# A change to a kernel

A Trainium2 kernel in raw Bass for eight cores. Each change is traced through the code before it is run; then its result is given, and at the end why.

## The inputs

From the reference program:

~~~python
kernel_name = 'mk_sandwich_d2_jaxref_1024_d2db8f'
~~~

The reference program's inputs, by name, type and shape, before any split over the cores:

~~~text
L0_attn_X: float32 [16, 2048, 1024]
L0_attn_Wq: float32 [1024, 1024]
L0_attn_bq: float32 [1024]
L0_attn_Wk: float32 [1024, 1024]
L0_attn_bk: float32 [1024]
L0_attn_Wv: float32 [1024, 1024]
L0_attn_bv: float32 [1024]
L0_ffn_W_r: float32 [1024, 1024]
L0_ffn_W_k: float32 [1024, 1024]
L0_ffn_W_v: float32 [1024, 1024]
L0_ffn_mu_r: float32 [1024]
L0_ffn_mu_k: float32 [1024]
L1_attn_Wq: float32 [1024, 1024]
L1_attn_Wk: float32 [1024, 1024]
L1_attn_Wv: float32 [1024, 1024]
L1_attn_Wpost: float32 [1024, 1024]
L1_ffn_w_gate: int32 [3072, 1024]
L1_ffn_w_up: int32 [3072, 1024]
L1_ffn_w_down: int32 [1024, 3072]
~~~

## The kernel

This version passes the check below. Parts that the changes do not touch are left out, as marked.

~~~python
import numpy as np
import concourse.bass as bass
import concourse.mybir as mybir
from concourse.bass_utils import run_bass_kernel_spmd
F32 = mybir.dt.float32
BF16 = mybir.dt.bfloat16
I32 = mybir.dt.int32
AF = mybir.ActivationFunctionType
ALU = mybir.AluOpType
AX = mybir.AxisListType
NSEQ = 2
S = 2048
D = 1024
DC = 8
NT = 16
NG = 4
TG = 512
HC = 24
NK = 3
NW = 3
# ... lines 21 to 26 left out
U = 0.22
LIGHT = 0.6 * 8 * U
M_ORDER = [(dc, half) for q in range(2) for half in range(2) for dc in range(4 * q, 4 * q + 4)]
# ... lines 30 to 32 left out
    def wait_ge(self, sem, n):
        if n > self.top.get(sem.name, 0):
            self.eng.wait_ge(sem, n)
            self.top[sem.name] = n
# ... lines 37 to 42 left out
class Sems:
    def __init__(self, nc):
        one = nc.alloc_semaphore
# ... lines 46 to 49 left out
        self.xa_in, self.xt_in = some("xa_in", 3), some("xt_in", 4)
        self.x1_out, self.x2_out = some("x1_out", 4), some("x2_out", 4)
# ... lines 52 to 57 left out
        self.z_in, self.out = some("z_in", 2), some("out", 2)
        self.const = one("const")
        self.a_agg, self.a_fac = one("a_agg"), one("a_fac")
        self.o_agg, self.o_fac = one("o_agg"), one("o_fac")
        self.b_agg, self.b_fac = one("b_agg"), one("b_fac")
        self.f_agg, self.f_fac = one("f_agg"), one("f_fac")
        self.c_agg, self.c_fac, self.c_kept = one("c_agg"), one("c_fac"), one("c_kept")
        self.p_agg, self.p_fac = one("p_agg"), one("p_fac")
# ... lines 66 to 71 stand in the diff
        self.m, self.m_act, self.m_dve = one("m"), one("m_act"), one("m_dve")
        self.bqk, self.mb, self.uw = one("bqk"), one("mb"), one("uw")
        self.g, self.g_ev, self.w0, self.cq = one("g"), one("g_ev"), one("w0"), one("cq")
        self.s, self.c4, self.e, self.em, self.rs = one("s"), one("c4"), one("e"), one("em"), one("rs")
        self.o_kept, self.x1 = one("o_kept"), one("x1")
        self.carry, self.mixk, self.mixr = one("carry"), one("mixk"), one("mixr")
# ... lines 78 to 88 left out
        self.gelu, self.wp, self.wp_ev = one("gelu"), one("wp"), one("wp_ev")
        self.p_kept, self.x3, self.h3 = one("p_kept"), one("x3"), one("h3")
        self.gate, self.tanh3, self.gate_ev = one("gate"), one("tanh3"), one("gate_ev")
        self.up, self.hh, self.dn, self.dn_ev = one("up"), one("hh"), one("dn"), one("dn_ev")
# ... lines 93 to 95 left out
class Mem:
    def __init__(self, nc):
# ... lines 98 to 115 left out
        self.xa = [sb(f"r_xa{i}", D, F32) for i in range(3)]
        self.xt = [sb(f"r_xt{i}", D, F32) for i in range(4)]
# ... lines 118 to 123 left out
        self.mm = sb("a_m", DC * D, BF16)
# ... lines 125 to 157 left out
        late = [sb(f"b_t{i}", D, BF16) for i in range(5, 9)]
# ... lines 159 to 163 left out
        self.hx3 = self.hx[:].rearrange("p (c s) -> p c s", s=528)
# ... lines 165 to 174 left out
        self.b_n = norm("b_pre")
# ... lines 176 to 205 left out
        self.h3 = sb("c_h3", DC * TG, BF16)
# ... lines 207 to 209 left out
        self.wg = [sb(f"c_wg{i}", D, BF16) for i in range(NW)]
        self.wu = [sb(f"c_wu{i}", D, BF16) for i in range(NW)]
# ... lines 212 to 214 left out
        self.hh = sb("c_hh", HC * TG, BF16)
        self.cth = [sb(f"c_th{i}", TG, F32) for i in range(2)]
# ... lines 217 to 228 left out
        self.ab = [ps[:, 2048 + b * 512: 2560 + b * 512] for b in range(2)]
# ... lines 230 to 232 left out
def place(t, k):
    j = k % RING
    return lambda a, n=1: t[:, j * 18 + a: j * 18 + a + n]
def stats(v, nc, sems, c, src):
    nc.vector.bn_stats(c(0, 6), src[:, 0:512])
    sems.t_parts.on(nc.vector.bn_stats(c(6, 6), src[:, 512:1024]))
    v.wait_ge(sems.t_parts.sem, sems.t_parts.n)
    return nc.vector.bn_aggr(c(12, 2), c(0, 12))
def root(g, nc, M, sems, c, var, eps, by=None):
    sems.t_var.on(nc.gpsimd.tensor_scalar(c(14), var, eps, 1.0, op0=ALU.add, op1=ALU.mult))
    g.wait_ge(sems.t_var.sem, sems.t_var.n)
    ins = nc.gpsimd.tensor_tensor(c(15), c(14), M.mhalf[:, 0:1], op=ALU.pow)
# ... lines 245 to 247 left out
        ins = nc.gpsimd.tensor_tensor(c(15), c(15), by, op=ALU.mult)
# ... lines 249 to 253 left out
def shifted(g, nc, M, sems, c, T, first=False):
    out = M.shift[:, T:T + 1] if first else c(16)
    ins = nc.gpsimd.tensor_scalar(out, c(12), c(15), -1.0, op0=ALU.mult, op1=ALU.mult)
# ... lines 257 to 259 left out
        ins = nc.gpsimd.tensor_tensor(M.shift[:, T:T + 1], M.shift[:, T:T + 1], c(16), op=ALU.add)
    return ins
def n_v1(T, h=1):
# ... lines 263 to 267 left out
def n_qk(G, is_q, p, h=1):
# ... lines 269 to 271 left out
def n_k_dve(G, is_q, p, h=1):
# ... lines 273 to 277 left out
def t2_free(w, P, sems, who):
    if who is None:
        return
# ... lines 281 to 287 stand in the diff
        w.wait_ge(sems.ka, n_keys(*who[1:]))
    elif who[0] == "q2":
        w.wait_ge(sems.nrm, n_nrm(*who[1:]))
    else:
        G, is_q, p = who[1:]
# ... lines 293 to 312 left out
        G, is_q, p = who[1:]
# ... lines 314 to 317 left out
def ab_free(w, sems, who):
# ... lines 319 to 338 left out
    else:
        w.wait_ge(sems.hh, who[1] + 1)
def ot_free(w, sems, who):
    if who is not None and who[0] == "again":
        w.wait_ge(sems.x3, who[1] + 1)
    elif who is not None:
        w.wait_ge(sems.z, who[1] + 1)
def o_free(w, sems, k):
    if k >= 27:
        w.wait_ge(sems.x2, k - 3 - 24 + 1)
    elif k >= 3:
# ... lines 350 to 357 stand in the diff
def h2_of(M, G):
    return M.h2[1 if G in (4, 6) else 0]
def att_rows(M, T):
    return lambda a: M.sm[:, (T % 4) * 8 + a: (T % 4) * 8 + a + 1]
class Order:
    def __init__(self):
        self.steps, self.at = [], set()
        self.now, self.due, self.n, self.inside = 0.0, [], 0, False
    def put(self, *step):
        self.at.add(step)
        self.steps.append(step)
    def after(self, us, go):
        self.n += 1
        self.due.append((self.now + us, self.n, go))
        self.due.sort(key=lambda d: d[:2])
    def tick(self, us):
        self.now += us
        if not self.inside:
            self.inside = True
            while self.due and self.due[0][0] <= self.now:
                self.due.pop(0)[2]()
            self.inside = False
    def until(self, *step):
        while step not in self.at:
            self.due.pop(0)[2]()
# ... lines 383 to 385 left out
class Plan(Order):
    def __init__(self):
        super().__init__()
        self.xa_in, self.xt_in = set(), set()
        self.turn_n, self.turn_at, self.h_out, self.h_outs = {}, [], {}, [0, 0]
# ... lines 391 to 394 left out
        self.ab, self.ab_had, self.n_ab = {}, [None] * 2, 0
        self.ot, self.ot_had, self.n_ot = {}, [None] * 3, 0
        self.sum_due, self.n_att, self.late_t2 = None, 0, False
        self.layer0()
# ... lines 399 to 410 stand in the diff
        if n >= 64 or n in self.xt_in:
            return
        if n >= 4:
            self.until(*(("x1_out", n - 4) if n - 4 < 32 else ("x2_out", n - 36)))
        if n >= 32:
            self.until("x1_out", n - 32)
        self.xt_in.add(n)
        self.put("xt", n)
# ... lines 419 to 429 left out
        at = k if k < 5 else k - 5
# ... lines 431 to 437 left out
    def take_ab(self, *who, bank=None):
        if bank is None:
            bank = self.n_ab % 2
            self.n_ab += 1
        self.ab[who] = bank, self.ab_had[bank]
        self.ab_had[bank] = who
    def turn_ab(self, *who):
        self.take_ab(*who, bank=self.n_ab % 2)
    def take_ot(self, *who):
        n = self.n_ot
        self.n_ot += 1
        had = self.ot_had[n % 3]
        if had is not None:
# ... lines 451 to 457 stand in the diff
            self.turn_at.append((kind, T))
            if n >= 2:
# ... lines 460 to 489 stand in the diff
        self.tick(8 * U)
    def w_col(self, G):
        if G >= 2:
            self.until("o_root", 4 * (G - 2) + 3)
        self.put("w", G)
        self.tick(1.0)
# ... lines 496 to 502 left out
    def layer0(self):
        self.put("open")
        for T in range(3):
            self.load_xa(T)
        self.put("l0_load")
        for T in range(3):
            self.prep(T)
        for T in range(3):
# ... lines 511 to 516 left out
        for T in range(3):
            self.after(0.6 + 1.3 * T, lambda T=T: self.put("v0_bias", T))
        for T in range(3, 8):
# ... lines 520 to 534 left out
        for T in range(2):
# ... lines 536 to 539 left out
        for T in range(32):
            self.tile(T)
            if 16 <= T < 24:
                for c in range(2):
                    self.put("load", "fk" if T < 20 else "fv", 2 * (T % 4) + c)
# ... lines 545 to 581 stand in the diff
                self.until("x1", T - 3)
            self.put("v0", T)
# ... lines 584 to 606 stand in the diff
        for c in range(DC):
            self.after(c * gap, lambda c=c: piece(c))
    def k_half(self, oc):
        self.until("mix", "k", 0, 7)
# ... lines 611 to 622 left out
    def f_tile(self, T):
        G = T // 4
# ... lines 625 to 639 left out
        self.tick(8 * U)
    def f_post(self, T):
        def add():
            self.put("x2", T)
# ... lines 644 to 657 stand in the diff
        self.put("v1", T, 0)
        self.tick(8 * U)
        self.put("v1", T, 1)
        self.tick(8 * U)
# ... lines 662 to 682 left out
        for ti in range(4):
# ... lines 684 to 692 left out
    def middle(self):
        self.put("middle")
        halves = [h for g in range(4) for h in ((self.q_first, g), (self.q_second, g))]
        for G in range(8):
# ... lines 697 to 703 left out
                break
            self.mix("r", G + 1, 2.3)
# ... lines 706 to 714 stand in the diff
                half, g = halves[G - 1]
                half(g)
        self.put("wp_load")
        self.after(20.0, lambda: self.h2_in(4))
# ... lines 719 to 721 left out
        for J in range(NK):
# ... lines 723 to 732 left out
        for T in range(4 * G, 4 * G + 4):
# ... lines 734 to 759 left out
    def beside(self):
# ... lines 761 to 767 left out
        for G in (4, 5, 6):
            for _ in self.projections(G):
# ... lines 770 to 777 left out
                while self.n_att * (72 - free) < 64 * (n - free):
                    self.go(1)
    def go(self, n):
        for _ in range(n):
            next(self.att)
# ... lines 783 to 805 stand in the diff
            cur = [n, n + 1] if n < 64 * NT else []
            for m in cur:
                self.until("total", m // NT // 8 // NG)
# ... lines 809 to 815 left out
            yield
    def load_x2(self, T):
        if T >= 3:
            self.until("h3", T - 3)
        self.put("x2_in", T)
# ... lines 821 to 827 stand in the diff
        def store():
            self.put("x3_out", T)
# ... lines 830 to 850 stand in the diff
                self.put("p_stat", T)
                self.after(3.8, add)
# ... lines 853 to 867 stand in the diff
            if G == 0 and hc % 3 == 1 and hc < 18:
# ... lines 869 to 929 stand in the diff
        yield from self.gate_up(0)
    def last(self):
        for G in range(1, 10):
# ... lines 933 to 946 left out
def pe_program(nc, M, sems, P):
    pe = Waits(nc.tensor)
    mm, S_ = nc.tensor.matmul, sems
    def chunk(out, w, oc, act, width):
        for dc in range(DC):
# ... lines 952 to 954 left out
    def rows(out, act, at, width, w, half, n=DC):
        for dc in range(n):
# ... lines 957 to 961 left out
        for dc in range(DC):
# ... lines 963 to 967 left out
    for step, *k in P.steps:
        if step == "flip":
            kind, T = k
# ... lines 971 to 1008 left out
        elif step == "m":
            n, = k
            dc, half = M_ORDER[n]
# ... lines 1012 to 1186 left out
        elif step == "score":
            n, = k
            J, tc = divmod(n, NT)
# ... lines 1190 to 1194 left out
            bank = M.pair[n % 2]
# ... lines 1196 to 1200 left out
        elif step == "weigh":
            n, = k
            J, tc = divmod(n, NT)
# ... lines 1204 to 1216 left out
        elif step == "a_flip":
# ... lines 1218 to 1220 left out
            pe.wait_ge(S_.gelu, n + 1)
# ... lines 1222 to 1225 left out
        elif step == "h3_flip":
# ... lines 1227 to 1229 left out
            pe.wait_ge(S_.h3, T + 1)
# ... lines 1231 to 1234 left out
        elif step == "wp":
# ... lines 1236 to 1240 left out
            rows(M.ab[b], M.aa, T % 4 * 128, TG, M.wp, half).then_inc(S_.wp, 1)
        elif step == "gate":
            n, = k
            pe.wait_ge(S_.w_in[n % NW], 32 * (n // NW + 1))
# ... lines 1245 to 1258 stand in the diff
            T, half, part = k
            b, who = P.ab["down", T, half]
            if part == 0:
                ab_free(pe, S_, who)
                pe.wait_ge(S_.hh, HC * (T // 4) + HC)
# ... lines 1264 to 1271 left out
def act_program(nc, M, sems, P):
    act = Waits(nc.scalar)
    do, S_ = nc.scalar.activation, sems
    for step, *k in P.steps:
        if step == "turn":
            kind, T = k
            n = P.turn_n[kind, T]
            fac, t = {"a": (S_.a_fac, M.a_n), "b": (S_.b_fac, M.b_n), "c": (S_.c_fac, M.c_n)}[kind]
# ... lines 1280 to 1295 stand in the diff
            c = place(t, T)
# ... lines 1297 to 1303 stand in the diff
                s, i = divmod(T, NT)
# ... lines 1305 to 1313 stand in the diff
        elif step == "m":
            n, = k
            dc, half = M_ORDER[n]
# ... lines 1317 to 1398 left out
        elif step == "score":
            n, = k
            J, tc = divmod(n, NT)
# ... lines 1402 to 1405 left out
            act.wait_ge(S_.negm, J // 8 // NG + 1)
            do(M.pt[n % 4][:], M.pair[n % 2], AF.Exp, bias=M.negm[:, at:at + 1]).then_inc(S_.exp, 1)
        elif step == "gelu":
            G, = k
            act.wait_ge(S_.fin, 8 * G + 8)
            for ti in range(4):
                a = M.ar[:, ti * D:(ti + 1) * D]
                do(a, a, AF.Gelu).then_inc(S_.gelu, 1)
        elif step == "gate":
# ... lines 1415 to 1417 left out
                act.wait_ge(S_.nrm, 64)
                for i in range(3):
                    act.wait_ge(S_.v_out[i], 16 * ((31 - i) // 3 + 1))
# ... lines 1421 to 1427 stand in the diff
    for step, *k in P.steps:
        if step == "a_stat":
            T, = k
            v.wait_ge(S_.xa_in[T % 3], 16 * (T // 3 + 1))
            if T >= RING:
                v.wait_ge(S_.normed, P.turn_n["a", T - RING] + 1)
            stats(v, nc, S_, place(M.a_n, T), M.xa[T % 3]).then_inc(S_.a_agg, 1)
        elif step == "o_stat":
            T, = k
            v.wait_ge(S_.v0_bias, T + 1)
            if T >= RING:
                v.wait_ge(S_.o_kept, T - RING + 1)
                v.wait_ge(S_.x1, T - RING + 1)
            o = M.vp[T] if T < 8 else M.o[(T - 8) % 3]
# ... lines 1442 to 1451 stand in the diff
            if T >= RING:
                v.wait_ge(S_.c_kept, T - RING + 1)
            stats(v, nc, S_, place(M.c_n, T), M.xt[(32 + T) % 4]).then_inc(S_.c_agg, 1)
        elif step == "p_stat":
# ... lines 1456 to 1460 left out
            stats(v, nc, S_, place(M.p_n3, T), M.ot[P.ot["again", T][0]]).then_inc(S_.p_agg, 1)
        elif step == "x3_stat":
            T, = k
            v.wait_ge(S_.x3, T + 1)
            if T >= RING:
                v.wait_ge(S_.h3, T - RING + 1)
            stats(v, nc, S_, place(M.x3_n, T), M.cx[T % 3]).then_inc(S_.x3_agg, 1)
        elif step == "d_stat":
            T, = k
            v.wait_ge(S_.dn_ev, 2 * T + 2)
# ... lines 1471 to 1488 stand in the diff
            v.wait_ge(S_.small_in, 48)
            if T >= 8:
                o_free(v, S_, T - 8)
            o = M.vp[T] if T < 8 else M.o[(T - 8) % 3]
            e.tensor_tensor(o[:], M.pair[T % 3 if T < 8 else 2], M.bvb[:], op=ALU.add).then_inc(S_.v0_bias, 1)
        elif step == "bqk":
# ... lines 1495 to 1498 left out
            e.tensor_reduce(M.bbs[:, 1:2], M.bpr[:], axis=AX.X, op=ALU.add).then_inc(S_.bqk, 1)
        elif step == "m":
            n, = k
            dc, half = M_ORDER[n]
# ... lines 1503 to 1544 left out
        elif step == "x1":
# ... lines 1546 to 1549 left out
            e.scalar_tensor_tensor(x[:], o[:], c(15), x[:], op0=ALU.mult, op1=ALU.add).then_inc(S_.x1, 1)
        elif step == "x2":
# ... lines 1552 to 1555 left out
            e.scalar_tensor_tensor(x[:], o[:], c(15), x[:], op0=ALU.mult, op1=ALU.add).then_inc(S_.x2, 1)
        elif step == "middle":
            v.wait_ge(S_.s, 32)
            v.wait_ge(S_.e, 32)
# ... lines 1560 to 1567 stand in the diff
            elif which == "r":
                v.wait_ge(S_.s, 28)
                if G:
                    v.wait_ge(S_.r, 4 * G)
            base, dst = (8, M.xk) if which == "k" else (0, M.xr)
            h1, hp = M.hx[:, c * 528 + 16: c * 528 + 528], M.hx[:, c * 528 + 15: c * 528 + 527]
            n = P.mix_n[which, G, c]
            if n >= 2:
                was, G_was, c_was = P.mix_at[n - 2]
                v.wait_ge(S_.mixk if was == "k" else S_.mixr, 8 * G_was + c_was + 1)
# ... lines 1578 to 1580 left out
            e.scalar_tensor_tensor(dst[:, c * TG:(c + 1) * TG], d[:], M.mu[:, base + c: base + c + 1], hp,
                                   op0=ALU.mult, op1=ALU.add).then_inc(S_.mixk if which == "k" else S_.mixr, 1)
        elif step == "kh":
# ... lines 1584 to 1586 left out
            e.tensor_tensor(M.ka[:, oc * TG:(oc + 1) * TG], t[:, 0:TG], t[:, 0:TG], op=ALU.mult).then_inc(S_.ka, 1)
# ... lines 1588 to 1660 left out
        elif step == "fin":
            J, = k
# ... lines 1663 to 1716 left out
        elif step == "h3":
# ... lines 1718 to 1727 left out
            e.tensor_scalar(M.ht[T % 2][:], M.cx[T % 3][:], c(15), c(17), op0=ALU.mult,
                            op1=ALU.add).then_inc(S_.h3, 1)
        elif step == "down":
            T, half, part = k
            if part == 2:
# ... lines 1733 to 1735 left out
                e.tensor_copy(M.ot[at][:, half * 512:(half + 1) * 512],
                              M.ab[P.ab["down", T, half][0]]).then_inc(S_.dn_ev, 1)
        elif step == "d_norm":
# ... lines 1739 to 1741 left out
            e.tensor_scalar(o[:], o[:], c(15), M.shift[:, T:T + 1], op0=ALU.mult, op1=ALU.add).then_inc(S_.d_norm, 1)
        elif step == "z":
            T, = k
            z, o = M.cz[T % 2], M.ot[P.ot["down", T][0]]
            v.wait_ge(S_.d_norm, T + 1)
            v.wait_ge(S_.z_in[T % 2], 16 * (T // 2 + 1))
            e.tensor_tensor(z[:], z[:], o[:], op=ALU.add).then_inc(S_.z, 1)
# ... lines 1749 to 1755 stand in the diff
            G, hc = divmod(n, HC)
            if n == 0:
                v.wait_ge(S_.t2_out[4], P.outs[4])
                for i in range(3):
                    v.wait_ge(S_.v_out[i], 16 * ((31 - i) // 3 + 1))
            v.wait_ge(S_.up, n + 1)
# ... lines 1762 to 1768 stand in the diff
    e, S_, step_done = nc.gpsimd, sems, sems.t_pool
    step_done.on(e.memset(M.ident[:], 0.0))
# ... lines 1771 to 1789 left out
    for step, *k in P.steps:
# ... lines 1791 to 1859 left out
        elif step == "l0_load":
            wk = lambda h: (M.wkT[:].rearrange("p (c d) -> p c d", d=D)[:, :, h * 512:(h + 1) * 512],
                            W["l0_wkT"].rearrange("(c p) d -> p c d", p=128)[:, :, h * 512:(h + 1) * 512])
            wq = lambda h: (M.wqT[:].rearrange("p (c d) -> p c d", d=D)[:, :, h * 512:(h + 1) * 512],
# ... lines 1864 to 1868 left out
            for h in range(2):
                dst, src = wk(h)
                e.dma_start(out=dst, in_=src).then_inc(S_.l0_wk[h], 16)
                dst, src = wq(h)
                e.dma_start(out=dst, in_=src).then_inc(S_.l0_wq[h], 16)
        elif step == "load":
# ... lines 1875 to 1882 left out
            src = W[{"fk": "f0_wkT", "fv": "f0_wvT", "fr": "f0_wrT", "wv": "l1_wv", "wq": "l1_wq", "wk": "l1_wk"}[nm]]
            e.dma_start(out=M.w[nm][:, c * D:(c + 1) * D], in_=src[c * 128:(c + 1) * 128, :]).then_inc(S_.w[nm], 16)
        elif step == "cast":
            n, = k
            nm, hc = ("wg", "wu")[n % 2], n // 2 * 2
# ... lines 1888 to 1895 left out
        elif step == "wp_load":
            g.wait_ge(S_.r, 32)
            e.dma_start(out=M.wp[:].rearrange("p (c d) -> p c d", d=D),
                        in_=W["l1_wp"].rearrange("(c p) d -> p c d", p=128)).then_inc(S_.wp_in, 16)
        elif step == "wd_load":
# ... lines 1901 to 1903 left out
            g.wait_ge(S_.up, 3 * c + 1)
            wd, at = (M.wd[0], c * 4 * D) if c < 2 else (M.wd[1], (c - 2) * 4 * D)
            e.dma_start(out=wd[:, at:at + 4 * D],
                        in_=W["f1_wd"][:, c * 4 * D:(c + 1) * 4 * D]).then_inc(S_.wd_in, 16)
def sp_program(nc, M, sems, P, W, SCR):
    sp = Waits(nc.sync)
    go, S_ = nc.sync.dma_start, sems
    tile = lambda of, T: of[T // NT, (T % NT) * 128:(T % NT + 1) * 128, :]
    for step, *k in P.steps:
        if step == "open":
            go(out=M.mu[:], in_=W["f0_mu"]).then_inc(S_.small_in, 16)
        elif step == "l0_load":
            go(out=M.bqk[:], in_=W["l0_bqk"]).then_inc(S_.small_in, 16)
            go(out=M.bvb[:], in_=W["l0_bvb"]).then_inc(S_.small_in, 16)
# ... lines 1918 to 1928 stand in the diff
                sp.wait_ge(S_.x1_out[n % 4], 16 * ((n - 4) // 4 + 1))
            elif n >= 36:
                sp.wait_ge(S_.x2_out[n % 4], 16 * ((n - 36) // 4 + 1))
            if n >= 32:
                sp.wait_ge(S_.x1_out[n % 4], 16 * ((n - 32) // 4 + 1))
            go(out=M.xt[n % 4][:], in_=tile(W["x"] if n < 32 else SCR["x1"], n % 32)).then_inc(S_.xt_in[n % 4], 16)
# ... lines 1935 to 1940 stand in the diff
            sp.wait_ge(S_.e, 32)
        elif step == "x2_out":
            T, = k
            sp.wait_ge(S_.x2, T + 1)
# ... lines 1945 to 1958 stand in the diff
                sp.wait_ge(S_.qk, n_qk(G - 1 if G < 4 else G - 2, False, 3))
            go(out=h2_of(M, G)[:].rearrange("p (t e) -> p t e", e=D),
               in_=SCR["h"][4 * G: 4 * G + 4].rearrange("t p e -> p t e")).then_inc(S_.h2_in, 16)
        elif step in ("v1", "nv"):
            T, h = k
            if h:
                s, i = divmod(T, NT)
                sp.wait_ge(S_.v1_ev, n_v1(T))
                go(out=SCR["v"][s].rearrange("c p (t e) -> p c t e", e=2 * VW)[:, :, i, :],
                   in_=M.vs[T % 3][:].rearrange("p (c e) -> p c e", e=2 * VW)).then_inc(S_.v_out[T % 3], 16)
        elif step in ("qk", "nqk"):
            G, is_q, p, h = k
            if h:
                s, gi = divmod(G, NG)
                if is_q and G < 4:
                    sp.wait_ge(S_.q_act, n_q_act(G, p))
                else:
                    sp.wait_ge(S_.k_dve, n_k_dve(G, is_q, p))
# ... lines 1977 to 1981 left out
                if at >= 5:
                    sp.wait_ge(t2_sem(S_, at), n - 16)
                go(out=out, in_=M.t2[at][:].rearrange("p (c t) -> p c t", t=TG)).then_inc(t2_sem(S_, at), 16)
        elif step == "prefetch":
            sp.wait_ge(S_.mixr, 64)
            sp.wait_ge(S_.fk, n_keys(7, 3))
        elif step == "kvq":
            J, = k
            G, pc = divmod(J, 8)
            s, gi = divmod(G, NG)
            for i in range(3):
                sp.wait_ge(S_.v_out[i], 16 * ((16 * s + 15 - i) // 3 + 1))
            for who in [("qk", G, True, pc // 2)] + [("qk", 4 * s + g4, False, pc // 2) for g4 in range(4)]:
                at, n = P.out_n[who]
                sp.wait_ge(t2_sem(S_, at), n)
            if J >= NK:
                sp.wait_ge(S_.weigh, NT * (J - NK + 1))
            go(out=M.qb[J % NK][:], in_=SCR["q"][s, gi, pc]).then_inc(S_.kvq[J % NK], 16)
            go(out=M.kb[J % NK][:], in_=SCR["k"][s, pc]).then_inc(S_.kvq[J % NK], 16)
# ... lines 2001 to 2007 stand in the diff
            T, = k
            if T >= 3:
                sp.wait_ge(S_.h3, T - 2)
                sp.wait_ge(S_.x3_out[T % 3], 16 * (T // 3))
            go(out=M.cx[T % 3][:], in_=tile(SCR["x2"], T)).then_inc(S_.x2_in[T % 3], 16)
        elif step == "w_in":
            n, = k
            if n >= NW:
                sp.wait_ge(S_.up, n - NW + 1)
            sp.wait_ge(S_.cast, 16 * HC)
            go(out=M.wg[n % NW][:], in_=SCR["wg"][n % HC]).then_inc(S_.w_in[n % NW], 16)
            go(out=M.wu[n % NW][:], in_=SCR["wu"][n % HC]).then_inc(S_.w_in[n % NW], 16)
        elif step == "x3_out":
            T, = k
            sp.wait_ge(S_.x3, T + 1)
            go(out=tile(SCR["x3"], T), in_=M.cx[T % 3][:]).then_inc(S_.x3_out[T % 3], 16)
        elif step == "z_in":
            T, = k
            if T >= 2:
                sp.wait_ge(S_.out[T % 2], 16 * (T // 2))
            else:
                for i in range(4):
                    sp.wait_ge(S_.t2_out[i], P.outs[i])
                sp.wait_ge(S_.nrm, 64)
            sp.wait_ge(S_.x3_out[T % 3], 16 * (T // 3 + 1))
            go(out=M.cz[T % 2][:], in_=tile(SCR["x3"], T)).then_inc(S_.z_in[T % 2], 16)
        elif step == "z":
            T, = k
            sp.wait_ge(S_.z, T + 1)
            go(out=tile(W["out"], T), in_=M.cz[T % 2][:]).then_inc(S_.out[T % 2], 16)
    for at in range(2):
        sp.wait_ge(S_.out[at], 256)
def build_program():
    nc = bass.Bass("TRN2", target_bir_lowering=False)
    W = {}
    for nm, shp, dt in [
# ... lines 2044 to 2048 left out
        ("f1_wg", [HC, 128, D], I32), ("f1_wu", [HC, 128, D], I32), ("f1_wd", [128, HC * D], I32),
    ]:
        W[nm] = nc.dram_tensor(nm, shp, dt, kind="ExternalInput").ap()
    W["out"] = nc.dram_tensor("out", [NSEQ, S, D], F32, kind="ExternalOutput").ap()
    SCR = {}
# ... lines 2054 to 2060 stand in the diff
    sems = Sems(nc)
    M = Mem(nc)
    with nc.psum_tensor("ps", [128, 3 * 1024], F32) as ps, nc.psum_tensor("p_t", [128, D], BF16) as p_t, \
# ... lines 2064 to 2068 left out
        pool_program(nc, M, sems, P, W, SCR)
        sp_program(nc, M, sems, P, W, SCR)
    return nc
def in_map_for_core(inputs, core):
    a = lambda n: np.asarray(inputs[n])
    turn = lambda n: np.ascontiguousarray(a(n).T)
# ... lines 2075 to 2089 left out
    for nm, src in (("f1_wg", "L1_ffn_w_gate"), ("f1_wu", "L1_ffn_w_up")):
# ... lines 2091 to 2098 left out
~~~

## The check

Each version is built for the chip and then run in the instruction-level simulator with its race detector on. The run must end, and the outputs must be finite and agree with the reference within bounds. A version can fail by a data race, a semaphore race, a deadlock, NaN or inf, wrong values, a read of memory that it has not written, or a refusal by the build. The simulator fills memory that was never written with NaN and refuses most reads of bytes that still belong to an earlier tile.

## Change 1, to the kernel above

~~~diff
--- before.py
+++ after.py
@@ -66,6 +66,7 @@
         self.x3_agg, self.x3_fac = one("x3_agg"), one("x3_fac")
         self.d_agg, self.d_fac = one("d_agg"), one("d_fac")
         self.normed, self.turned, self.h_out = one("normed"), one("turned"), some("h_out", 2)
+        self.hx_in = one("hx_in")
         self.h2_in = one("h2_in")
         self.flipped = one("flipped")
         self.v0, self.v0_bias = one("v0"), one("v0_bias")
@@ -281,7 +282,7 @@
     if who[0] == "middle":
         w.wait_ge(sems.x2, 32)
         for T in (30, 31):
-            stored(w, sems, P, T)
+            stored(w, sems, P, "c", T)
     elif who[0] == "kh":
         w.wait_ge(sems.ka, who[1] + 1)
     elif who[0] == "k":
@@ -350,8 +351,8 @@
         w.wait_ge(sems.x1, k - 3 + 8 + 1)
 def turned(w, sems, P, kind, T):
     w.wait_ge(sems.flipped, P.turn_n[kind, T] + 1)
-def stored(w, sems, P, T):
-    at, n = P.h_out[T]
+def stored(w, sems, P, kind, T):
+    at, n = P.h_out[kind, T]
     w.wait_ge(sems.h_out[at], n)
 def t2_sem(sems, k):
     return sems.t2_out[k if k < 5 else k - 5]
@@ -399,12 +400,10 @@
         self.middle()
         self.last()
     def load_xa(self, n):
-        if n >= 64 or n in self.xa_in:
+        if n >= 32 or n in self.xa_in:
             return
         if n >= 3:
-            self.until("turn", *(("a", n - 3) if n - 3 < 32 else ("b", n - 35)))
-        if n >= 32:
-            self.until("x1_out", n - 32)
+            self.until("turn", "a", n - 3)
         self.xa_in.add(n)
         self.put("xa", n)
     def load_xt(self, n):
@@ -451,7 +450,7 @@
             self.until(*(("x3", had[1]) if had[0] == "again" else ("z", had[1])))
         self.ot[who] = n % 3, had
         self.ot_had[n % 3] = who
-    def turn(self, kind, T, lag, used, before=None):
+    def turn(self, kind, T, lag, used, behind=2.4):
         def apply():
             n = len(self.turn_n)
             self.turn_n[kind, T] = n
@@ -460,30 +459,32 @@
                 self.until("flip", *self.turn_at[n - 2])
             self.put("turn", kind, T)
             used()
-            self.after(2.4, flip)
+            self.after(behind, flip)
         def flip():
             n = self.turn_n[kind, T]
             if n:
                 self.until("flip", *self.turn_at[n - 1])
-            if before is not None:
-                before()
             self.put("flip", kind, T)
-            if kind == "c":
+            if kind != "a":
                 self.h_outs[n % 2] += 16
-                self.h_out[T] = n % 2, self.h_outs[n % 2]
-                self.after(2.0, lambda: self.put("h_out", T))
+                self.h_out[kind, T] = n % 2, self.h_outs[n % 2]
+                self.after(2.0, lambda: self.put("h_out", kind, T))
             self.tick(0.5)
         self.after(lag, apply)
     def prep(self, T):
         self.load_xa(T)
         self.put("a_stat", T)
-        self.turn("a", T, 3.6, lambda: self.load_xa(T + 3))
-    def prep1(self, G, ti):
-        T = 4 * G + ti
-        self.load_xa(32 + T)
+        self.turn("a", T, 3.6, lambda: self.load_xa(T + 3), 2.4 if T < 11 else 4.0)
+    def prep1(self, T):
         self.put("b_stat", T)
-        self.turn("b", T, 4.2, lambda: self.load_xa(32 + T + 3),
-                  lambda: self.until("mix", "r", G - 1, 7) if G and ti == 0 else None)
+        def out():
+            self.put("x1_out", T)
+        self.turn("b", T, 4.2, out, 4.5)
+    def hx_load(self, G):
+        self.until("h_out", "b", 4 * G + 3)
+        if G:
+            self.until("mix", "r", G - 1, 7)
+        self.put("hx_in", G)
     def g_chunk(self, G, oc):
         self.until("flip", "a", 4 * G + 3)
         self.put("g", G, oc)
@@ -545,37 +546,36 @@
             if 28 <= T < 30:
                 for c in range(4):
                     self.put("load", "fr", 4 * (T % 2) + c)
+            if T == 22:
+                self.hx_load(0)
             if T == 25:
                 self.after(9.0, lambda: self.mix("k", 0, 1.7))
             if T == 28:
                 self.mix("r", 0, 2.4)
+        self.after(1.0, lambda: self.hx_load(1))
         for n in range(24):
-            self.after(0.5 + 2.6 * n, lambda n=n: self.put("load", ("wv", "wq", "wk")[n // 8], n % 8))
+            self.after(0.5 + 4.2 * n, lambda n=n: self.put("load", ("wv", "wq", "wk")[n // 8], n % 8))
     def tile(self, T):
         G, ti = divmod(T, 4)
         ncols = (T % NT + 1) * 128
         if T + 12 < 32:
             self.prep(T + 12)
-        elif 24 <= T < 26:
-            self.prep1(0, 2 * (T - 24))
-            self.after(5.0, lambda: self.prep1(0, 2 * (T - 24) + 1))
-        elif T >= 30:
-            self.prep1(1, 2 * (T - 30))
-            self.after(5.0, lambda: self.prep1(1, 2 * (T - 30) + 1))
-        self.load_xt(T + 2)
         if T >= 1:
             self.until("e", T - 1)
         self.put("s", T)
         self.tick(8 * U * ncols / 512)
+        if ti == 0 and G:
+            self.w_col(G)
         if T >= 4:
             self.until("o_root", T - 4)
         self.put("s_max", T)
+        late = ti == 0 and T >= 8
         lag = 0.3 + ncols / 1024 * 1.1
         self.after(lag, lambda: self.put("e", T))
         self.after(lag + ncols / 1024 * 1.05 + 0.9, lambda: self.put("sums", T))
-        if G < 7:
+        if G < 7 and not late:
             self.g_chunk(G + 1, 2 * ti)
-        else:
+        elif G == 7:
             self.k_half(2 * ti)
         if T >= 8:
             if T >= 11:
@@ -584,23 +584,24 @@
             self.put("v0_bias", T)
             self.tick(16 * U)
         self.put("o_stat", T)
+        if G < 7 and late:
+            self.g_chunk(G + 1, 2 * ti)
         def root():
             self.until("sums", T)
             self.put("o_root", T)
             self.after(3.2, add)
         def add():
             self.put("x1", T)
-            self.after(2.2, lambda: self.put("x1_out", T))
+            self.after(1.6, lambda: self.prep1(T))
         self.after(2.4, root)
         if G < 7:
             self.g_chunk(G + 1, 2 * ti + 1)
-            if ti == 3:
-                self.w_col(G + 1)
         else:
             self.k_half(2 * ti + 1)
+        self.load_xt(T + 2)
     def mix(self, which, G, gap):
         def piece(c):
-            self.until("flip", "b", 4 * G + 3)
+            self.until("hx_in", G)
             self.mix_n[which, G, c] = len(self.mix_at)
             self.mix_at.append((which, G, c))
             self.put("mix", which, G, c)
@@ -644,14 +645,14 @@
             self.after(2.6, prep2)
         def prep2():
             self.put("c_stat", T)
-            self.turn("c", T, 4.2, out)
+            self.turn("c", T, 4.2, out, 5.0)
         def out():
             self.put("x2_out", T)
             self.after(12.0, lambda: self.load_xt(32 + T + 4))
         self.after(4.6, add)
     def h2_in(self, g):
         for ti in range(4):
-            self.until("h_out", 4 * g + ti)
+            self.until("h_out", "c", 4 * g + ti)
         self.put("h2_in", g)
     def v_tile(self, T):
         self.take_pair("v1", T)
@@ -706,9 +707,8 @@
             for p in range(4):
                 self.keys(G + 1, p)
             if G < 6:
-                for ti in range(4):
-                    self.after(1.0 + 4.2 * ti, lambda G=G, ti=ti: self.prep1(G + 2, ti))
-                self.after(22.0, lambda G=G: (self.until("flip", "b", 4 * G + 11), self.mix("k", G + 2, 2.2)))
+                self.after(7.0, lambda G=G: self.hx_load(G + 2))
+                self.after(18.0, lambda G=G: self.mix("k", G + 2, 2.2))
             if G == 0:
                 self.after(20.0, lambda: self.h2_in(0))
             else:
@@ -783,23 +783,22 @@
             self.n_att += 1
     def finish(self, J):
         if J and J % 8 == 0:
-            self.until("gelu", J // 8 - 1)
-            self.until("a_flip", J // 2 - 1)
+            assert ("a_flip", J // 2 - 1) in self.at
         self.put("fin", J)
         if J + NK < 64:
             self.put("kvq", J + NK)
         if J % 8 == 7:
-            self.after(2.5, lambda: self.gelu(J // 8))
-    def gelu(self, G):
-        def flip(n):
-            if n % 4:
-                self.until("a_flip", n - 1)
-            self.turn_ab("a_flip", n)
-            self.put("a_flip", n)
-            self.tick(0.5)
-        self.put("gelu", G)
-        for ti in range(4):
-            self.after(2.6 + 2.0 * ti, lambda ti=ti: flip(4 * G + ti))
+            self.after(2.5, lambda: self.put("gelu", J // 8))
+    def a_flip(self, n):
+        self.until("gelu", n // 4)
+        self.turn_ab("a_flip", n)
+        self.put("a_flip", n)
+        self.tick(0.5)
+    def h3_flip(self, T):
+        self.until("h3", T)
+        self.turn_ab("h3_flip", T)
+        self.put("h3_flip", T)
+        self.tick(0.5)
     def attention(self):
         prev = []
         for n in range(0, 64 * NT + 2, 2):
@@ -821,7 +820,7 @@
     def again(self, T):
         self.take_ot("again", T)
         self.until("x2_in", T)
-    def w_post(self, T, nxt):
+    def w_post(self, T):
         def add():
             self.put("x3", T)
             self.after(2.6, store)
@@ -830,21 +829,12 @@
             self.put("x3_stat", T)
             self.after(3.8, h3)
         def h3():
-            if T >= 2:
-                self.until("h3_flip", T - 2)
+            assert T < 2 or ("h3_flip", T - 2) in self.at
             self.put("h3", T)
-            self.after(1.6, flip)
             if T + 3 < 32:
                 self.load_x2(T + 3)
-        def flip():
-            if T:
-                self.until("h3_flip", T - 1)
-            self.turn_ab("h3_flip", T)
-            self.put("h3_flip", T)
-            self.tick(0.5)
+        self.again(T)
         for half in range(2):
-            if half and nxt:
-                self.again(T + 1)
             self.take_ab("wp", T, half)
             self.put("wp", T, half)
             if half:
@@ -853,15 +843,14 @@
             self.tick(8 * U)
             yield LIGHT
     def gate_up(self, G):
+        b = self.n_ab % 2
         for hc in range(HC):
             n = G * HC + hc
-            for q in range(4):
-                self.until("h3_flip", 4 * G + q)
-            self.take_ab("gate", n, bank=0)
+            self.take_ab("gate", n, bank=b)
             self.put("gate", n)
             self.tick(8 * U)
             yield 8 * U
-            self.take_ab("up", n, bank=1)
+            self.take_ab("up", n, bank=1 - b)
             self.put("up", n)
             if n + NW < 8 * HC:
                 self.put("w_in", n + NW)
@@ -869,61 +858,74 @@
                 self.put("wd_load", hc // 3)
             self.tick(8 * U)
             yield 8 * U
-    def down(self, T):
+    def down(self, T, half, turns=()):
         def stat():
             self.put("d_stat", T)
             self.after(3.8, norm)
         def norm():
             self.put("d_norm", T)
             self.after(1.6, lambda: self.put("z", T))
-        self.take_ot("down", T)
-        if T >= 2:
-            self.until("z", T - 2)
-        self.put("z_in", T)
-        for half in range(2):
-            self.take_ab("down", T, half)
-            for k in range(3):
-                self.put("down", T, half, k)
-                if k == 2 and half:
-                    self.after(1.2, stat)
-                self.tick(8 * U)
-                yield LIGHT
+        turns = dict(turns)
+        if half == 0:
+            if T >= 2:
+                self.until("z", T - 2)
+            self.put("z_in", T)
+        self.take_ab("down", T, half)
+        for k in range(3):
+            if half == 0 and k == 2:
+                self.take_ot("down", T)
+            self.put("down", T, half, k)
+            if k == 2 and half:
+                self.after(1.2, stat)
+            self.tick(8 * U)
+            if k in turns:
+                turns[k]()
+            yield LIGHT
     def ffn(self, G):
         if G == 1:
             yield from self.first_ffn()
             return
-        for _ in self.down(4 * (G - 2)):
+        d, w = 4 * (G - 2), 4 * (G - 1)
+        if G == 9:
+            for T in range(d, d + 4):
+                for half in range(2):
+                    for us in self.down(T, half):
+                        yield us if T > d else 0.0
+            return
+        a = lambda ti: lambda: self.a_flip(w + ti)
+        h = lambda ti: lambda: self.h3_flip(w + ti)
+        for _ in self.down(d, 0):
             yield 0.0
-        if G <= 8:
-            self.until("a_flip", 4 * G - 1)
-            self.again(4 * (G - 1))
-        yield from self.down(4 * (G - 2) + 1)
-        if G <= 8:
-            yield from self.w_post(4 * (G - 1), True)
-            yield from self.w_post(4 * (G - 1) + 1, True)
-            yield from self.w_post(4 * (G - 1) + 2, False)
-        for k, w in enumerate(self.down(4 * (G - 2) + 2)):
-            yield w
-            if k == 0 and G <= 8:
-                self.again(4 * (G - 1) + 3)
-            if k == 2 and G <= 8:
-                yield from self.w_post(4 * (G - 1) + 3, False)
-        yield from self.down(4 * (G - 2) + 3)
-        if G <= 8:
-            yield from self.gate_up(G - 1)
+        for _ in self.down(d, 1, {0: a(0), 1: a(1)}):
+            yield 0.0
+        yield from self.down(d + 1, 0, {0: a(2), 1: a(3)})
+        yield from self.w_post(w)
+        yield from self.down(d + 1, 1)
+        yield from self.w_post(w + 1)
+        yield from self.down(d + 2, 0, {0: h(0)})
+        yield from self.w_post(w + 2)
+        yield from self.down(d + 2, 1, {0: h(1)})
+        yield from self.w_post(w + 3)
+        yield from self.down(d + 3, 0, {1: h(2)})
+        yield from self.down(d + 3, 1, {1: h(3)})
+        yield from self.gate_up(G - 1)
     def first_ffn(self):
         last = self.projections(7)
-        for _ in range(6):
-            next(last)
-            yield 0.0
-        self.until("a_flip", 3)
-        self.again(0)
+        for n in range(7):
+            us = next(last)
+            if n >= 3:
+                self.a_flip(n - 3)
+            yield us
         for T in range(4):
-            if T == 3:
-                self.again(3)
-            for w in self.w_post(T, T < 2):
-                yield w
-                yield next(last)
+            for us in self.w_post(T):
+                yield us
+                us = next(last)
+                yield us
+            if T:
+                self.h3_flip(T - 1)
+        for n in range(5):
+            yield next(last)
+        self.h3_flip(3)
         yield from last
         self.sums()
         self.bound(1)
@@ -1245,14 +1247,14 @@
             pe.wait_ge(S_.h3_flipped, 4 * (n // HC) + 4)
             ab_free(pe, S_, P.ab["gate", n][1])
             for dc in range(DC):
-                ins = mm(M.ab[0], M.wg[n % NW][:, dc * 128:(dc + 1) * 128], M.h3[:, dc * TG:(dc + 1) * TG],
+                ins = mm(M.ab[P.ab["gate", n][0]], M.wg[n % NW][:, dc * 128:(dc + 1) * 128], M.h3[:, dc * TG:(dc + 1) * TG],
                          start=(dc == 0), stop=(dc == DC - 1))
             ins.then_inc(S_.gate, 1)
         elif step == "up":
             n, = k
             ab_free(pe, S_, P.ab["up", n][1])
             for dc in range(DC):
-                ins = mm(M.ab[1], M.wu[n % NW][:, dc * 128:(dc + 1) * 128], M.h3[:, dc * TG:(dc + 1) * TG],
+                ins = mm(M.ab[P.ab["up", n][0]], M.wu[n % NW][:, dc * 128:(dc + 1) * 128], M.h3[:, dc * TG:(dc + 1) * TG],
                          start=(dc == 0), stop=(dc == DC - 1))
             ins.then_inc(S_.up, 1)
         elif step == "down":
@@ -1280,16 +1282,16 @@
             act.wait_ge(fac, T + 1)
             if n >= 2:
                 was, t_was = P.turn_at[n - 2]
-                if was == "c":
-                    stored(act, S_, P, t_was)
+                if was != "a":
+                    stored(act, S_, P, was, t_was)
                 else:
                     act.wait_ge(S_.turned, n - 1)
             if kind == "a":
                 src = M.xa[T % 3]
                 act.wait_ge(S_.xa_in[T % 3], 16 * (T // 3 + 1))
             elif kind == "b":
-                src = M.xa[(32 + T) % 3]
-                act.wait_ge(S_.xa_in[(32 + T) % 3], 16 * ((32 + T) // 3 + 1))
+                src = M.xt[T % 4]
+                act.wait_ge(S_.x1, T + 1)
             else:
                 src = M.xt[(32 + T) % 4]
                 act.wait_ge(S_.x2, T + 1)
@@ -1297,7 +1299,7 @@
             do(M.h[n % 2][:], src[:], AF.Identity, scale=c(15), bias=c(17)).then_inc(S_.normed, 1)
         elif step == "flip":
             kind, T = k
-            n, (G, ti) = P.turn_n[kind, T], divmod(T, 4)
+            n = P.turn_n[kind, T]
             act.wait_ge(S_.turned, n + 1)
             src = M.p_t[:].rearrange("p (c d) -> p c d", d=128)
             if kind == "a":
@@ -1305,9 +1307,6 @@
                 if s:
                     act.wait_ge(S_.mb, 1)
                 dst = M.h0[s][:].rearrange("p (c s) -> p c s", s=S)[:, :, i * 128:(i + 1) * 128]
-            elif kind == "b":
-                act.wait_ge(S_.carry, G + 1)
-                dst = M.hx3[:, :, 16 + ti * 128: 16 + (ti + 1) * 128]
             else:
                 dst, src = M.h[n % 2][:], M.p_t[:]
             do(dst, src, AF.Identity).then_inc(S_.flipped, 1)
@@ -1421,7 +1420,7 @@
             act.wait_ge(S_.gate, n + 1)
             if n >= 2:
                 act.wait_ge(S_.hh, n - 1)
-            do(M.cth[n % 2][:], M.ab[0], AF.Tanh, scale=1.0 / 254).then_inc(S_.tanh3, 1)
+            do(M.cth[n % 2][:], M.ab[P.ab["gate", n][0]], AF.Tanh, scale=1.0 / 254).then_inc(S_.tanh3, 1)
 def dve_program(nc, M, sems, P):
     v = Waits(nc.vector)
     e, S_, step_done = nc.vector, sems, sems.t_dve
@@ -1442,10 +1441,10 @@
             stats(v, nc, S_, place(M.o_n, T), o).then_inc(S_.o_agg, 1)
         elif step == "b_stat":
             T, = k
-            v.wait_ge(S_.xa_in[(32 + T) % 3], 16 * ((32 + T) // 3 + 1))
+            v.wait_ge(S_.x1, T + 1)
             if T >= RING:
                 v.wait_ge(S_.normed, P.turn_n["b", T - RING] + 1)
-            stats(v, nc, S_, place(M.b_n, T), M.xa[(32 + T) % 3]).then_inc(S_.b_agg, 1)
+            stats(v, nc, S_, place(M.b_n, T), M.xt[T % 4]).then_inc(S_.b_agg, 1)
         elif step == "c_stat":
             T, = k
             v.wait_ge(S_.x2, T + 1)
@@ -1471,18 +1470,18 @@
             if T >= RING:
                 v.wait_ge(S_.d_norm, T - RING + 1)
             stats(v, nc, S_, place(M.d_n, T), M.ot[P.ot["down", T][0]]).then_inc(S_.d_agg, 1)
-        elif step == "flip":
-            kind, T = k
-            G, ti = divmod(T, 4)
-            if kind == "b" and ti == 0:
-                if G:
-                    v.wait_ge(S_.mixr, 8 * G)
-                    v.wait_ge(S_.mixk, 8 * G)
-                    turned(v, S_, P, "b", T - 1)
-                if G % 4 == 0:
-                    e.memset(M.hx3[:, :, 15:16], 0.0).then_inc(S_.carry, 1)
-                else:
-                    e.tensor_copy(M.hx3[:, :, 15:16], M.hx3[:, :, 527:528]).then_inc(S_.carry, 1)
+        elif step == "hx_in":
+            G, = k
+            if G:
+                v.wait_ge(S_.mixr, 8 * G)
+                v.wait_ge(S_.mixk, 8 * G)
+                v.wait_ge(S_.hx_in, 64 * G)
+            else:
+                v.wait_ge(S_.x1, 8)
+            if G % 4 == 0:
+                e.memset(M.hx3[:, :, 15:16], 0.0).then_inc(S_.carry, 1)
+            else:
+                e.tensor_copy(M.hx3[:, :, 15:16], M.hx3[:, :, 527:528]).then_inc(S_.carry, 1)
         elif step == "v0_bias":
             T, = k
             v.wait_ge(S_.v0, T + 1)
@@ -1560,8 +1559,7 @@
         elif step == "mix":
             which, G, c = k
             v.wait_ge(S_.small_in, 48)
-            for ti in range(4):
-                turned(v, S_, P, "b", 4 * G + ti)
+            v.wait_ge(S_.hx_in, 64 * (G + 1))
             v.wait_ge(S_.carry, G + 1)
             if which == "k" and G:
                 v.wait_ge(S_.fk, 4 * G + 4)
@@ -1749,7 +1747,7 @@
         elif step == "gate":
             n, = k
             v.wait_ge(S_.tanh3, n + 1)
-            e.scalar_tensor_tensor(M.cth[n % 2][:], M.cth[n % 2][:], 1.0, M.ab[0], op0=ALU.add,
+            e.scalar_tensor_tensor(M.cth[n % 2][:], M.cth[n % 2][:], 1.0, M.ab[P.ab["gate", n][0]], op0=ALU.add,
                                    op1=ALU.mult).then_inc(S_.gate_ev, 1)
         elif step == "up":
             n, = k
@@ -1762,7 +1760,7 @@
             v.wait_ge(S_.gate_ev, n + 1)
             if G:
                 v.wait_ge(S_.dn, 8 * G)
-            e.tensor_tensor(M.hh[:, hc * TG:(hc + 1) * TG], M.cth[n % 2][:], M.ab[1],
+            e.tensor_tensor(M.hh[:, hc * TG:(hc + 1) * TG], M.cth[n % 2][:], M.ab[P.ab["up", n][0]],
                             op=ALU.mult).then_inc(S_.hh, 1)
 def pool_program(nc, M, sems, P, W, SCR):
     g = Waits(nc.gpsimd)
@@ -1918,11 +1916,8 @@
         elif step == "xa":
             n, = k
             if n >= 3:
-                was = ("a", n - 3) if n < 35 else ("b", n - 35)
-                sp.wait_ge(S_.normed, P.turn_n[was] + 1)
-            if n >= 32:
-                sp.wait_ge(S_.x1_out[n % 4], 16 * ((n - 32) // 4 + 1))
-            go(out=M.xa[n % 3][:], in_=tile(W["x"] if n < 32 else SCR["x1"], n % 32)).then_inc(S_.xa_in[n % 3], 16)
+                sp.wait_ge(S_.normed, P.turn_n["a", n - 3] + 1)
+            go(out=M.xa[n % 3][:], in_=tile(W["x"], n)).then_inc(S_.xa_in[n % 3], 16)
         elif step == "xt":
             n, = k
             if 4 <= n < 36:
@@ -1935,6 +1930,7 @@
         elif step == "x1_out":
             T, = k
             sp.wait_ge(S_.x1, T + 1)
+            sp.wait_ge(S_.normed, P.turn_n["b", T] + 1)
             go(out=tile(SCR["x1"], T), in_=M.xt[T % 4][:]).then_inc(S_.x1_out[T % 4], 16)
         elif step == "middle":
             sp.wait_ge(S_.s, 32)
@@ -1945,14 +1941,21 @@
             sp.wait_ge(S_.normed, P.turn_n["c", T] + 1)
             go(out=tile(SCR["x2"], T), in_=M.xt[(32 + T) % 4][:]).then_inc(S_.x2_out[T % 4], 16)
         elif step == "h_out":
-            T, = k
-            n = P.turn_n["c", T]
+            kind, T = k
+            n = P.turn_n[kind, T]
             sp.wait_ge(S_.flipped, n + 1)
-            go(out=SCR["h"][T], in_=M.h[n % 2][:]).then_inc(S_.h_out[n % 2], 16)
+            go(out=SCR["h1" if kind == "b" else "h"][T], in_=M.h[n % 2][:]).then_inc(S_.h_out[n % 2], 16)
+        elif step == "hx_in":
+            G, = k
+            sp.wait_ge(S_.carry, G + 1)
+            for ti in range(4):
+                stored(sp, S_, P, "b", 4 * G + ti)
+                go(out=M.hx3[:, :, 16 + ti * 128: 16 + (ti + 1) * 128],
+                   in_=SCR["h1"][4 * G + ti].rearrange("p (c s) -> p c s", s=128)).then_inc(S_.hx_in, 16)
         elif step == "h2_in":
             G, = k
             for ti in range(4):
-                stored(sp, S_, P, 4 * G + ti)
+                stored(sp, S_, P, "c", 4 * G + ti)
             if G == 4:
                 sp.wait_ge(S_.r, 32)
             elif G:
@@ -2001,7 +2004,7 @@
             go(out=M.vb[J % NK][:], in_=SCR["v"][s, pc]).then_inc(S_.kvq[J % NK], 16)
         elif step == "last":
             for T in (30, 31):
-                stored(sp, S_, P, T)
+                stored(sp, S_, P, "c", T)
             for q in range(4):
                 sp.wait_ge(S_.x2_out[q], 128)
         elif step == "x2_in":
@@ -2054,7 +2057,7 @@
     for nm, shp, dt in [
         ("x1", [NSEQ, S, D], F32), ("x2", [NSEQ, S, D], F32), ("x3", [NSEQ, S, D], F32),
         ("q", [NSEQ, NG, DC, 128, TG], BF16), ("k", [NSEQ, DC, 128, S], BF16), ("v", [NSEQ, DC, 128, NT * 2 * VW], BF16),
-        ("wg", [HC, 128, D], BF16), ("wu", [HC, 128, D], BF16), ("h", [NSEQ * NT, 128, D], BF16),
+        ("wg", [HC, 128, D], BF16), ("wu", [HC, 128, D], BF16), ("h", [NSEQ * NT, 128, D], BF16), ("h1", [NSEQ * NT, 128, D], BF16),
     ]:
         SCR[nm] = nc.dram_tensor("s_" + nm, shp, dt, kind="Internal").ap()
     P = Plan()
~~~

### Trace

1. Hunks in order.
- Sems: adds `hx_in`. `stored` and `P.h_out` are now keyed by `(kind, T)`.
- `load_xa`: only 32 loads, freed by turn "a".
- `turn`: takes `behind`. Every kind but "a" now gets an `h_out` step 2.0 after its flip, and `h_outs` counts them.
- `prep1(T)`: reads xt and emits `x1_out` from the turn. `hx_load` is new.
- Layer-0 loop: `hx_load(0)` at T=22, `prep1` after every `x1`, `load_xt(T + 2)` moved to the tile's end, `w_col` and `g_chunk` reordered.
- `mix` gates on `hx_in`. "c" turns get behind 5.0. The middle uses `hx_load`.
- a_flip, h3_flip, w_post, gate_up, down, ffn and first_ffn: PE order made explicit, with gate/up banks taken from `P.ab`.
- ACT turn: waits `stored` when `was != "a"`. "b" reads `M.xt[T % 4]`. ACT flip for "b" writes `M.h[n % 2]`.
- DVE: b_stat reads xt, the carry moves to the `hx_in` step, and mix waits `hx_in`.
- SP: `x1_out` also waits `normed` of turn b. `h_out` takes a kind, `hx_in` is new, and scratch `h1` is added.

2. `hx_in` counts. Four DMAs add 64 per group, and mix waits `64 * (G + 1)`. Could group G+1 DMAs fill group G's count? SP waits `carry` G+2 first. DVE gives that carry only after `mixr`/`mixk` reach 8(G+1) and `hx_in` reaches 64(G+1). Only the full total is ever waited on, so this closes.

3. Overwrite of hx. Columns 16..527 are read by the mixes and by the carry copy of column 527. SP's `sp.wait_ge(S_.carry, G + 1)` follows both. The G=0 aliases of hx are in left-out lines. The printed wait is `x1` 8.

4. xt slot reuse. Turn b on ACT and b_stat on DVE read `M.xt[T % 4]`. `x1_out` waits `normed` of that turn, and normed needs `b_fac`, so it follows the stats. The next `xt` waits `x1_out`. Memory is ordered, but SP now waits on ACT's turn.

5. Who does turn b on ACT wait for? `if was != "a": stored(act, S_, P, was, t_was)`, where `was` is turn n-2. That needs the SP step `h_out` of turn n-2. SP runs steps in list order, so `h_out` of n-2 has to stand before the `x1_out` of turn n, because `x1_out` waits for normed of n. Does the plan guarantee this? `apply` only does `self.until("flip", *self.turn_at[n - 2])`, then puts "turn", and `used()` puts `x1_out` at once. `h_out` comes 2.0 after the flip through `after`. Nothing printed forces it first, so the plan's clock decides.

6. Clock by hand, with t=0 at the start of tile 0 and U=0.22. A g_chunk ticks 1.76, s ticks 0.44*(T+1), and each flip ticks 0.5. The prelude's leftover dues are in left-out lines and are taken as empty.
- Tile 0: a12 due 3.6. o_stat(0) at 2.2, root due 4.6. At 3.96 a12 is put, its flip due 7.96.
- Tile 1: o_root(0) at 4.84, add due 8.04. o_stat(1) at 6.6. By 8.36: turn a13, its flip due 12.36; then flip a12 moves the clock to 8.86; then x1(0), with prep1(0) due 10.46.
- Tile 2: o_root(1) at 10.18, add due 13.38. At 11.94 b_stat(0), turn b0 due 16.14, and o_stat(2). By 13.7: flip a13 (clock 14.2), turn a14 with flip due 18.2, x1(1), prep1(1) due 15.8.

7. End of tile 2: `load_xt(4)` does `until("x1_out", 0)`. Popping in due order at 14.2 gives root(2), with add due 17.4; prep1(1), with turn b1 due 18.4; then turn b0 and x1_out 0, with flip b0 due 14.2+4.5=18.7.

8. Tile 3:
- a15 is due 17.8. s ends at 15.96, the first g_chunk at 17.72, the second at 19.48.
- At the second, a15 applies. Its n-2 is a14, so flip a14 is forced (clock 19.98) and turn a15 is put.
- Then b1, due 18.4, applies. The turns run a14, b0, a15, b1, so n-2 is b0. Flip b0 is not yet placed. `until` pops it: `h_out` b0 is scheduled at 21.98 and the clock goes to 20.48.
- The next lines put turn b1 and x1_out 1.
- The list order is therefore flip b0, turn b1, x1_out 1, and only later h_out b0.

9. Run on the engines. ACT at turn b1 waits for `h_out[at]` to reach b0's count. The only increment is the DMA in SP's `h_out` b0 step. SP is at x1_out 1, on `sp.wait_ge(S_.normed, P.turn_n["b", 1] + 1)`, and ACT's turn b1 is what raises it. SP cannot pass that wait, so each holds the other. The two h parities do not help: b0 and b1 share `n % 2`.

10. Does the result hang on the assumed empty prelude? Extra dues could shift moments. Safety needs b(T+1) at least 4.5+2.0=6.5 after b(T) on every early tile. These tiles last about 5 to 7, and one "a" turn falls between two b turns up to T=19. Worse, `load_xt(T + 2)` forces turn b(T-2) by the end of tile T without advancing the clock much. Whenever `apply` has to force the b flip itself, `h_out` is always behind the new turn. Several early tiles would each have to avoid this.

11. Does the older use for "c" contradict this? There n-2 is now c(T-2) from c2 on, because `middle` schedules no b turns of its own, so two long tiles separate them. It is the a/b alternation at short tiles that is new.

12. Remaining places. Gate and up both take `P.ab[...]`, PE writers and ACT/DVE readers alike, and b is constant within a group. `h_outs` in flip order is consistent with `until("flip", n - 1)`. `h1` is written by h_out, and each of the four tiles is read after its own `stored`. None of these is met before tile 3.

13. Weighing. Memory accesses look ordered. The wait cycle of ACT turn b1 → SP h_out b0 → SP x1_out 1 → ACT turn b1 follows from static program order, so it stops every schedule early in layer 0. The only reserve is the left-out prelude's effect on the plan's clock. The forecast is a deadlock.

Verdict before the run: it deadlocks (chance of passing: 10 in 100).

### Result

The version deadlocked.

~~~text
DeadlockException: Deadlock detected!
simulate(): machine quiescent with 5 timeline(s) still parked — deadlock:
  Core 0: ACT waits for SP, SP waits for ACT.
  Core 0: ACT is stuck at I-25058 (EventSemaphore, just before kernel.py:1299): h_out1 (Sem178) is 0 and must be >= 16. SP I-37667 (DMACopy, kernel.py:1947) would add 16, but comes 5 instructions after I-37662, where SP is stuck; 35 more instructions would add to it.
  Core 0: SP is stuck at I-37662 (EventSemaphore, just before kernel.py:1934): normed (Sem175) is 17 and must be >= 18. ACT I-25060 (Activation, kernel.py:1299) would add 1, but comes 2 instructions after I-25058, where ACT is stuck; 78 more instructions would add to it.
  Core 0: DVE is stuck at I-30147 (EventSemaphore, just before kernel.py:1541): em (Sem197) is 4 and must be >= 5. ACT I-25071 (Activation, kernel.py:1336) would add 1, but comes 13 instructions after I-25058, where ACT is stuck; 27 more instructions would add to it.
  Core 0: PE is stuck at I-1019 (EventSemaphore, just before kernel.py:980): normed (Sem175) is 17 and must be >= 18. ACT I-25060 (Activation, kernel.py:1299) would add 1, but comes 2 instructions after I-25058, where ACT is stuck; 78 more instructions would add to it.
  Core 0: PL is stuck at I-35513 (EventSemaphore, just before kernel.py:243): a_agg (Sem158) is 17 and must be >= 18. DVE I-30161 (BNStatsAggregate, kernel.py:241) would add 1, but comes 14 instructions after I-30147, where DVE is stuck; 14 more instructions would add to it.
~~~

## Trying a fix

Steps 5 to 9 found this cycle. b1 is turn 17: ACT needs h_out1 at 16 from turn 15, b0, while SP's x1_out 1 needs normed at 18. The plan must put h_out of turn n-2 before turn n, without popping unrelated dues.

~~~diff
--- before.py
+++ after.py
@@ -458,4 +458,6 @@
             if n >= 2:
                 self.until("flip", *self.turn_at[n - 2])
+                if self.turn_at[n - 2][0] != "a":
+                    self.put_h_out(*self.turn_at[n - 2])
             self.put("turn", kind, T)
             used()
@@ -469,7 +471,10 @@
                 self.h_outs[n % 2] += 16
                 self.h_out[kind, T] = n % 2, self.h_outs[n % 2]
-                self.after(2.0, lambda: self.put("h_out", kind, T))
+                self.after(2.0, lambda: self.put_h_out(kind, T))
             self.tick(0.5)
         self.after(lag, apply)
+    def put_h_out(self, kind, T):
+        if ("h_out", kind, T) not in self.at:
+            self.put("h_out", kind, T)
     def prep(self, T):
         self.load_xa(T)
~~~

The needed h_out now precedes every turn that waits for it, so it also precedes that turn's x1_out, x2_out or xa load. Its own wait is for a flip already listed. The membership test keeps the later callback from storing twice, and per-parity counts keep their order. No plan time moves. The remaining risk is a second fault that the early deadlock hid, in the hx loads, the aliases of hx or the new PE order, part of which rests on left-out lines. Chance of passing: 68 in 100.

The patched version passed the check.

The pass confirms that storing turn n-2 first breaks the cycle; the patched version was not run on a chip. It cures the fault, keeps the whole change, and gives up only the 2.0 delay of a store that a turn needs. "without popping unrelated dues" is no requirement: `until` pops dues for the flip just before. Nor must h_out of turn n-2 stand before turn n itself: it has to stand in SP's list before any SP step that waits on that turn, as `x1_out` does. "No plan time moves" holds for the added `put` alone: an `until` on that h_out can now return after fewer pops.

## Why change 1 failed

An in-order queue cannot reach a step behind its own wait; the code and the message show this. Before the change a turn waited for a store only when turn n - 2 was a "c" turn. Behind an a or b turn it waited on `turned`, and `x1_out` waited only on `x1`. A chip would be harmed: the Trainium skill's page "Debugging Trainium Hangs" lists unsatisfiable semaphore waits as a cause of hangs (not run).

The trace in hindsight. The forecast was right, and steps 5 to 9 decided it. The pass of the patched version bears them out.

Step 10 has a loose number: "These tiles last about 5 to 7" does not hold for tile 0. By step 6's own clock, tile 0 takes 3.96 and tile 1 takes 8.86 − 3.96 = 4.90. Tile 2 takes 5.34, inside that range. Shorter tiles only strengthen its point.

Steps 6 to 8 guessed an empty prelude, since those lines are left out. The result settles that doubt, because the stop falls at exactly the turn they predicted.

To carry over. When one queue waits for a store that another queue issues, and that second queue also waits for something that the first does only after its own wait, check in the emitted step order that the store stands before the second queue's wait, whichever of the two waits is new. A delay on a planner's clock does not guarantee this.
